# A change to a kernel

A Trainium2 kernel in raw Bass. Each change is traced through the code before it is run; then its result is given, and at the end why.

## The inputs

From the reference program:

~~~python
kernel_name = 'mk_vit_tower_postln_d1_tok_img768_r4_7d75a7'
~~~

The reference program's inputs, by name, type and shape:

~~~text
x: float32 [64, 3, 224, 224]
L0_tok_cls_token: float32 [1, 1, 192]
L0_tok_W: float32 [192, 6912]
L0_tok_b: float32 [192]
L0_attn_W_attn: float32 [192, 576]
L0_attn_b_attn: float32 [576]
L0_attn_W_proj: float32 [192, 192]
L0_attn_b_proj: float32 [192]
L0_ffn_ln1_g: float32 [192]
L0_ffn_ln1_b: float32 [192]
L0_ffn_qkv_w: float32 [576, 192]
L0_ffn_proj_w: float32 [192, 192]
L0_ffn_proj_b: float32 [192]
L0_ffn_ln2_g: float32 [192]
L0_ffn_ln2_b: float32 [192]
L0_ffn_gate_w: float32 [8, 192]
L0_ffn_gate_b: float32 [8]
L0_ffn_w1: float32 [8, 768, 192]
L0_ffn_b1: float32 [8, 768]
L0_ffn_w2: float32 [8, 192, 768]
L0_ffn_b2: float32 [8, 192]
~~~

## The kernel

This version passes the check below. Parts that the changes do not touch are left out, as marked.

~~~python
from contextlib import ExitStack
import numpy as np
import concourse.bass as bass
from concourse import mybir
F32 = mybir.dt.float32
I32 = mybir.dt.int32
ALU = mybir.AluOpType
ACT = mybir.ActivationFunctionType
AX_X = mybir.AxisListType.X
P = 128
BATCH, CHANNELS, SIDE = 64, 3, 224
IMGS = BATCH * CHANNELS
# ... lines 13 to 19 left out
DIM = 192
# ... lines 21 to 38 left out
EXPERTS, HIDDEN, TOPK = 8, 768, 2
# ... lines 40 to 42 left out
TT = -(-TOKENS // P)
TPAD = TT * P
TC = 3 * P
NC = TT // 3
MT = TOKENS * TOPK // P + EXPERTS - 1
SHARE_T = TT - 1
TAIL = TOKENS - SHARE_T * P
def constants():
# ... lines 51 to 94 left out
    return {"dft": dft, "rank_row": np.ascontiguousarray(rank_row), "swaps": swaps, "rank": rank, "causal": causal, "spread": spread, "own_v": own_v, "identity": np.eye(P, dtype=np.float32),
# ... lines 96 to 105 left out
def at_least(eng, sem, n):
    if not (isinstance(n, int) and n <= 0):
        eng.wait_ge(sem, n)
# ... lines 109 to 131 left out
BODY_G = 4
# ... lines 133 to 135 left out
def spectrum(nc, ctx, sem, xh, table, dft_in, power, w_tok, wt, wt_in, load_constants):
    sb = lambda name, shape, dt=F32: ctx.enter_context(nc.sbuf_tensor(name, shape, dt))
# ... lines 138 to 163 left out
    def program_sync(sp):
# ... lines 165 to 178 left out
        AHEAD = 2 * BODY_G
# ... lines 180 to 183 left out
        for p in range(PASSES - 1):
            first = PASS_ENDS[p] + AHEAD
# ... lines 186 to 207 left out
    def program_pool(pool):
        def fold_group(g, j):
            pool.wait_ge(img_in[j % Y_RING], g // Y_RING * 16 + 16)
            at_least(pool, dft1_done, (g - FOLD_RING + 1) * UPG)
            pool.tensor_tensor(fold[:, j % FOLD_RING, 0], img[:, j % Y_RING, 0], img[:, j % Y_RING, 1], ALU.add
                               ).then_inc(fold_done, 1)
        def sum_group(g, j):
            pool.wait_ge(sq_done, UPG * (g + 1))
            at_least(pool, root_done, g - SS_RING + 1)
            for s in range(2):
                last = pool.tensor_tensor(ss[:, j % SS_RING, s], uv[:, j % UV_RING, s, :, 0:FREQ],
                                          uv[:, j % UV_RING, 1 - s, :, FREQ:PAIR], ALU.add)
# ... lines 220 to 294 left out
    def program_vector(dve):
        def fold_columns(u, j):
# ... lines 297 to 299 left out
            for part, op in ((0, ALU.add), (1, ALU.subtract)):
# ... lines 301 to 307 left out
        def combine(u, j):
# ... lines 309 to 313 left out
            for part, op in ((0, ALU.subtract), (1, ALU.add)):
# ... lines 315 to 327 left out
def tokens_of_rings(nc, ctx, sem, rank_row, swaps, index_in, a, table, raw, wt, wt_in, x_all, spare, W, xT, spectrum_done):
    ps = W["psum"]
    sb = lambda name, shape, dt=F32: ctx.enter_context(nc.sbuf_tensor(name, shape, dt))
# ... lines 331 to 337 left out
    tok = x_all[:, 0:BINS // 2, :]
    batchT = sb("batchT", [KH + 1, 2, 2, P])
    in_x = x_all.rearrange("p t e -> p (t e)")
# ... lines 341 to 367 left out
    def program_sync(sp):
        spectrum_done(sp)
        for dst, src in ((ring_pos[:, :, :], a["ring_pos"]), (b_tok[:, :], a["b_tok"].to_broadcast([P, DIM])),
                         (cls[:, :], a["cls"].to_broadcast([BATCH, DIM])),
                         (cls_pos[:, :], a["cls_pos"].to_broadcast([BATCH, DIM]))):
# ... lines 373 to 415 left out
    def program_tensor(pe):
        pe.wait_ge(wt_in, 16 * CHANNELS)
        def turn(b, j):
# ... lines 419 to 426 left out
            for h in range(2):
                last = pe.transpose(ps[0:KH, 2, h * P:h * P + rows_of], source[:, h * KH:(h + 1) * KH],
                                    W["identity"][0:rows_of, 0:rows_of])
# ... lines 430 to 512 left out
    def program_vector(dve):
# ... lines 514 to 517 left out
        dve.tensor_tensor(cls[:, :], cls[:, :], cls_pos[:, :], ALU.add).then_inc(cls_set, 1)
        dve.tensor_tensor(ring_pos[:, :, :], ring_pos[:, :, :], b_tok[:, None, :].to_broadcast([P, BINS // 2, DIM]),
                          ALU.add).then_inc(adds_set, 1)
        dve.wait_ge(adds_set, 1)
        def finish(q, j):
            dve.wait_ge(points_used, (q + 1) * CHUNKS)
            dve.tensor_tensor(tok[:, bass.ds(q, 1), :], ps[:, j % 2, None, 0:DIM], ring_pos[:, bass.ds(q, 1), :], ALU.add
                              ).then_inc(tok_out, 1)
        def batch_k(b, h):
# ... lines 527 to 531 left out
            dve.tensor_tensor(by_position(k_own[:, h], first, count),
                              part[:, None, :, :].to_broadcast([KH, HPH, count, BATCH]),
                              W["own"][:, :, None, None].to_broadcast([KH, HPH, count, BATCH]), ALU.mult).then_inc(k_out, 1)
        def join_ends(t):
            at_least(dve, patch_stored[t % 2], t // 2 * 16)
            for e in range(2):
                dve.wait_ge(ends_scaled_done, 2 * t + e + 1)
                dve.scalar_tensor_tensor(
# ... lines 540 to 543 left out
                    op0=ALU.mult, op1=ALU.add).then_inc(patch_done, 1)
        def step(n, j, pair):
# ... lines 546 to 550 left out
            for half in range(2):
                kept = rows[:, j % RING, half, :].rearrange("p (d b) -> p d b", b=BATCH)
                other = scaled[:, j % SCALED, half, :].rearrange("p (d b) -> p d b", b=BATCH)
                last = dve.scalar_tensor_tensor(out=points[:, j % SWAPPED].rearrange("p c s h b -> p (c s) h b")[:, :, half, :],
                                                in0=kept, scalar=swaps[:, 1, bass.ds(2 * n + half, 1)], in1=other,
                                                op0=ALU.mult, op1=ALU.add)
# ... lines 557 to 572 left out
def busy_work(pe, W, bank, count):
    wide = bank.rearrange("p (r n) -> p r n", n=P)
    for _ in range(count):
        pe.matmul(wide, W["identity"], W["all_ones"][:, None, :].to_broadcast([P, 4, P]), start=True, stop=True)
# ... lines 577 to 605 left out
def inverse_root(pool, W, var, sem, done_before):
    pool.tensor_scalar(var, var, EPS, None, ALU.add).then_inc(sem, 1)
    pool.wait_ge(sem, done_before + 1)
    pool.tensor_tensor(var, var, W["minus_half"][:, :, None].to_broadcast([P, var.shape[1], 1]), ALU.pow
# ... lines 610 to 612 left out
        last = dve.bn_stats(st[:, t, :], x[:, t, :])
# ... lines 614 to 616 left out
        last = dve.bn_aggr(mv[:, t, :], st[:, t, :])
    last.then_inc(sem, 1)
def normalise(dve, c, x, mv, out, powed, sem):
    dve.wait_ge(powed, 2 * (c + 1))
    for t in range(c * 3, c * 3 + 3):
        last = dve.tensor_scalar(out[:, t, :], x[:, t, :], mv[:, t, 0:1], mv[:, t, 1:2], ALU.subtract, ALU.mult)
    last.then_inc(sem, 1)
def attention(sem, name, W, B, layer, raw, x_all, ready):
    S = lambda n: sem(f"{name}_{n}")
    psum = W["psum"]
# ... lines 627 to 629 left out
    xin = W["normed"] if L1 else x_all
    z = W["z"] if L1 else x_all
# ... lines 632 to 645 left out
        first, last = [min(BATCH, n * TC // SEQ) for n in (c, c + 1)]
# ... lines 647 to 677 left out
    def program_sync(sp):
        if not L1:
            ready(sp)
            for c in range(NC):
                full = min((c + 1) * 3, TOKENS // P)
                sp.dma_start(x_all[:, c * 3:full, :],
                             raw[c * TC:full * P, :].rearrange("(t p) e -> p t e", p=P)).then_inc(raw_in[c], 16)
            sp.dma_start(x_all[0:TAIL, TT - 1, :], raw[SHARE_T * P:TOKENS, :]).then_inc(raw_in[NC - 1], 16)
# ... lines 686 to 689 left out
    def program_pool(pool):
        pool.wait_ge(W["in"], W["in_n"])
        pool.wait_ge(W["fills_set"], 2)
        for c in range(NC if L1 else NC + 1):
# ... lines 694 to 699 left out
            if L1:
                pool.wait_ge(z_done, 3 * (c + 1))
                part = slice(c * 3, c * 3 + 3)
                pool.tensor_tensor(x_all[:, part, :], z[:, part, :], x_all[:, part, :], ALU.add).then_inc(twice, 1)
    def program_tensor(pe):
        pe.wait_ge(W["in"], W["in_n"])
        def x_transposes(c):
            pe.wait_ge(xin_done, c + 1)
            for h in range(2):
                at_least(pe, xT_done, 2 * c - 1 + h if c else 0)
                for i in range(3):
                    last = pe.transpose(psum[0:KH, X_BANK + h, i * P:(i + 1) * P], xin[:, c * 3 + i, h * KH:(h + 1) * KH],
                                        W["identity"])
# ... lines 713 to 757 left out
        def p_transposes(u):
            pe.wait_ge(exped, u + 1)
            at_least(pe, pT_done, u)
            for n in range(LANES):
                last = pe.transpose(psum[0:HS, TURN_BANK, n * P:(n + 1) * P],
                                    s[:, u % 4, n * HPH:(n + 1) * HPH, :].rearrange("p h t -> p (h t)"), W["identity"])
# ... lines 764 to 776 left out
        def o_transposes(u):
# ... lines 778 to 780 left out
            for n in range(LANES):
                last = pe.transpose(psum[0:KH, BACK_BANK, n * P:(n + 1) * P],
                                    o[:, u % 2, n * HPH:(n + 1) * HPH, :].rearrange("p h d -> p (h d)"), W["identity"])
# ... lines 784 to 794 left out
        def t_transposes(c):
            pe.wait_ge(normed, c + 1)
            at_least(pe, tT_done, 2 * c)
            for h in range(2):
                for i in range(3):
                    last = pe.transpose(psum[0:KH, h, i * P:(i + 1) * P],
                                        W["normed"][:, c * 3 + i, h * KH:(h + 1) * KH], W["identity"])
# ... lines 802 to 830 left out
    def program_scalar(act):
# ... lines 832 to 873 left out
        if L1:
            for c in range(NC):
                act.wait_ge(t_tr, c + 1)
                for h in range(2):
                    act.activation(W["tT"][:, h, c * TC:(c + 1) * TC], psum[0:KH, h, 0:TC], ACT.Identity,
                                   scale=W["g2"][:, h:h + 1], bias=W["b2"][:, h:h + 1]).then_inc(tT_done, 1)
# ... lines 880 to 889 left out
    def program_vector(dve):
        dve.wait_ge(W["in"], W["in_n"])
        def place_k(c):
            first, last_img = images_of(c)
            n = (last_img - first) * SEQ
            for h in range(2):
                dve.wait_ge(qk_mm, c * 4 + 3 + h)
                dve.tensor_tensor(k_own[:, h, :, first * SEQ:last_img * SEQ],
                                  psum[0:KH, QK_BANK[2 + h], None, 0:n].to_broadcast([KH, HPH, n]),
                                  W["own"][:, :, None].to_broadcast([KH, HPH, n]), ALU.mult).then_inc(k_dve, 1)
# ... lines 900 to 903 left out
        def mask_and_max(u):
            dve.wait_ge(sc_mm, u + 1)
            at_least(dve, p_tr, u - 3)
            scores = psum[:, SCORE_BANK, 0:2 * HEADS * SEQ].rearrange("p (h t) -> p h t", t=SEQ)
            if not L1:
                dve.tensor_tensor(s[:, u % 4], scores, W["causal"][:, None, :].to_broadcast([P, 2 * HEADS, SEQ]), ALU.add
                                  ).then_inc(maxed, 1)
                dve.wait_ge(maxed, marks * u + 1)
                scores = s[:, u % 4]
            dve.tensor_reduce(mx[:, u, :], scores, AX_X, ALU.max).then_inc(maxed, 1)
            dve.wait_ge(maxed, marks * (u + 1))
            dve.tensor_tensor(s[:, u % 4], scores, mx[:, u, :, None].to_broadcast([P, 2 * HEADS, SEQ]), ALU.subtract
                              ).then_inc(less, 1)
        def sums(u):
            dve.wait_ge(exped, u + 1)
            dve.tensor_reduce(rs[:, u, :], s[:, u % 4], AX_X, ALU.add).then_inc(summed, 1)
            dve.wait_ge(summed, 2 * u + 1)
            dve.reciprocal(rs[:, u, :], rs[:, u, :]).then_inc(summed, 1)
        def share_out(u):
            dve.wait_ge(av, u + 1)
            dve.wait_ge(summed, 2 * (u + 1))
            at_least(dve, o_tr, u - 1)
            dve.tensor_tensor(o[:, u % 2], psum[:, VALUE_BANK, 0:2 * DIM].rearrange("p (h d) -> p h d", d=HEAD),
                              rs[:, u, :, None].to_broadcast([P, 2 * HEADS, HEAD]), ALU.mult).then_inc(o_done, 1)
        def place_v(u):
            dve.wait_ge(own_mm, u + 1)
            for r in range(0, LANES, 2):
                last = dve.tensor_tensor(v_own[u // (G // 2)][:, u % (G // 2), r:r + 2],
                                         psum[0:HS, OWN_BANK + r:OWN_BANK + r + 2, 0:2 * DIM].rearrange(
                                             "p r (g e) -> p r g e", g=2),
                                         W["own_v"][:, None, None, :].to_broadcast([HS, 2, 2, DIM]), ALU.mult)
            last.then_inc(v_done, 1)
        by_units([(1, mask_and_max), (2, sums), (1, place_v), (3, share_out)])
        for c in range(NC + 1 if L1 else NC + 2):
            if c < NC:
                if not L1:
                    dve.wait_ge(raw_in[c], 32 if c == NC - 1 else 16)
                for t in range(c * 3, c * 3 + 3):
                    dve.wait_ge(proj, t + 1)
                    dve.tensor_tensor(z[:, t, :], psum[:, OUT_BANK + t % 4, 0:DIM], x_all[:, t, :], ALU.add
                                      ).then_inc(z_done, 1)
                dve.wait_ge(z_done, 3 * (c + 1))
                statistics(dve, c, z, st, mv, stat1)
            if 1 <= c <= NC:
                normalise(dve, c - 1, z, mv, W["normed"] if L1 else x_all, pow1, normed)
                if not L1:
                    dve.wait_ge(normed, c)
                    statistics(dve, c - 1, x_all, B["st_next"], B["mv_next"], stat0)
            if not L1 and c >= 2:
                normalise(dve, c - 2, x_all, B["mv_next"], W["normed"], pow0, xin_done)
        dve.wait_ge(normed, NC)
    def done(eng):
        eng.wait_ge(normed, NC)
        if L1:
            eng.wait_ge(tT_done, 2 * NC)
            eng.wait_ge(twice, NC)
    return program_sync, program_pool, program_tensor, program_scalar, program_vector, done
def experts(nc, ctx, sem, W, x_all, rows_n, acc, out, attention_done):
    sb = lambda n, shape, dt=F32: ctx.enter_context(nc.sbuf_tensor(f"moe_{n}", shape, dt))
    S = lambda n: sem(f"moe_{n}")
    w1, normed = W["w1_buf"], W["normed"]
    w2 = W["w2_buf"]
    rowin = sb("rowin", [P, 4, 2 * P])
    rowT = sb("rowT", [P, 2, 2, P])
    w1_now = sb("w1_now", [P, 2, W1_COLS])
    hT = W["z"].rearrange("p t e -> p (t e)")[:, 0:2 * HIDDEN].rearrange("p (r n) -> p r n", r=2)
    y = sb("y", [P, 4, DIM])
    logits = sb("logits", [P, TT, EXPERTS])
    top = sb("top", [P, TT, 8])
    topi = sb("topi", [P, TT, 8], mybir.dt.uint32)
    topf = sb("topf", [P, TT, TOPK])
    e21 = sb("e21", [P, TT])
    den = sb("den", [P, TT])
    share = sb("share", [P, TT, TOPK])
    pick = sb("pick", [P, TOPK, TT, EXPERTS])
    cw = sb("cw", [P, TT, EXPERTS])
    cwT = sb("cwT", [EXPERTS, TPAD])
    both = sb("both", [P, TT + 1, EXPERTS])
    count = sb("count", [P, EXPERTS])
    over = sb("over", [P, EXPERTS, TT])
    tiles = sb("tiles", [P, EXPERTS])
    upto = sb("upto", [P, EXPERTS, EXPERTS])
    end = sb("end", [P, EXPERTS])
# ... lines 987 to 992 stand in the diff
    at_f = sb("at_f", [P, 2, TOPK * TT])
    at_lane = W["tT_all"].rearrange("p a n -> p (a n)").rearrange("p (n m) -> p n m", m=P)
    at_tile = sb("at_tile", [P, TOPK * TT, MT])
    sent = sb("sent", [P, TOPK * TT, 2, MT])
    unused = sb("unused", [P, MT])
    source = sb("source", [P, MT], I32)
    target = sb("target", [P, MT], I32)
    slot_share = sb("slot_share", [P, MT])
    past = sb("past", [1, MT, EXPERTS])
    tile_f = sb("tile_f", [1, MT])
    tile_expert = sb("tile_expert", [1, MT], I32)
    st = sb("st", [P, TT, 6])
    mv = sb("mv", [P, TT, 2])
    psum = W["psum"]
    w2_in, route_mm, route, e_done, counted, slot_done = (
        S("w2_in"), S("route_mm"), S("route"), S("e_done"), S("counted"), S("slot"))
    row_in, x_tr, rowT_done, w1_set, h_mm, g_done, y_mm, y_done = (
        [S(f"row_in{i}") for i in range(4)], S("x_tr"), S("rowT"), S("w1_set"), S("h_mm"), S("g_done"),
        S("y_mm"), S("y"))
    marked, found, rows_known, base_stored, added = S("marked"), S("found"), S("rows_known"), S("base_stored"), S("added")
    back_in = [S(f"back_in{c}") for c in range(NC)]
# ... lines 1014 to 1020 stand in the diff
        lags = max(lag for lag, _ in parts)
        def step(n, j):
            for lag, f in parts:
                if not isinstance(n, int) or lag <= n < MT + lag:
                    f(n - lag, (j - lag) % U)
        first = 2 * U
        pipeline(eng, step, first, [(first, MT, U)], MT + lags)
    def expert_of(i, engine):
        return nc.values_load(tile_expert[0:1, bass.ds(i, 1)], engines=[engine], min_val=0, max_val=EXPERTS - 1,
                              skip_runtime_bounds_check_because="the table is clamped to the last expert")
    def program_sync(sp):
        attention_done(sp)
        for e in range(0, EXPERTS, 2):
            sp.dma_start(w2[:, e:e + 2], W["w2"][e * HT:(e + 2) * HT].rearrange("(e m) p n -> p e m n", m=HT)
                         ).then_inc(w2_in, 16)
        def by_chunks(c):
            full = min((c + 1) * 3, SHARE_T)
            return slice(c * TC, full * P), slice(c * 3, full)
        sp.wait_ge(W["fills_set"], 1)
        sp.dma_start(acc[TOKENS:TOKENS + P, :], W["zeros"]).then_inc(base_stored, 16)
        for c in range(NC):
            sp.wait_ge(biased, 3 * (c + 1))
            rows, tiles_of = by_chunks(c)
            sp.dma_start(acc[rows, :].rearrange("(t p) e -> p t e", p=P), x_all[:, tiles_of, :]).then_inc(base_stored, 16)
        sp.dma_start(acc[SHARE_T * P:TOKENS, :], x_all[0:TAIL, SHARE_T, :]).then_inc(base_stored, 16)
        sp.wait_ge(added, 16 * MT)
        for c in range(NC):
            rows, tiles_of = by_chunks(c)
            sp.dma_start(x_all[:, tiles_of, :], acc[rows, :].rearrange("(t p) e -> p t e", p=P)).then_inc(back_in[c], 16)
        sp.dma_start(x_all[0:TAIL, SHARE_T, :], acc[SHARE_T * P:TOKENS, :]).then_inc(back_in[NC - 1], 16)
        flat = out.rearrange("b s e -> (b s) e")
        for c in range(NC):
            sp.wait_ge(final, c + 1)
            full = min((c + 1) * 3, SHARE_T)
            sp.dma_start(flat[c * TC:full * P, :].rearrange("(t p) e -> p t e", p=P), normed[:, c * 3:full, :]
                         ).then_inc(out_done, 16)
        sp.dma_start(flat[SHARE_T * P:TOKENS, :], normed[0:TAIL, SHARE_T, :]).then_inc(out_done, 16)
        sp.wait_ge(out_done, 16 * (NC + 1))
    def program_pool(pool):
        pool.wait_ge(W["rows_stored"], STORED)
        pool.wait_ge(rows_known, 1)
        def fetch(i):
            at_least(pool, x_tr, i - 3)
            pool.indirect_dma_start(out=rowin[:, i % 4, :], out_offset=None, in_=rows_n,
                                    in_offset=bass.IndirectOffsetOnAxis(ap=source[:, i, None], axis=0)
                                    ).then_inc(row_in[i % 4], 16)
        def add(i):
            pool.wait_ge(y_done, i + 1)
            if i == 0:
                pool.wait_ge(rows_known, 2)
                pool.wait_ge(base_stored, 16 * (NC + 2))
            else:
                pool.wait_ge(added, 16 * i)
            pool.indirect_dma_start(out=acc, out_offset=bass.IndirectOffsetOnAxis(ap=target[:, i, None], axis=0),
                                    in_=y[:, i % 4, :], in_offset=None, compute_op=ALU.add).then_inc(added, 16)
        for i in range(MT + AHEAD):
            if i < MT:
                fetch(i)
            if i >= AHEAD:
                add(i - AHEAD)
        for c in range(NC):
            pool.wait_ge(stat, 2 * (c + 1))
            inverse_root(pool, W, mv[:, c * 3:c * 3 + 3, 1:2], powed, 2 * c)
    def program_tensor(pe):
        attention_done(pe)
        pe.wait_ge(W["in"], W["in_n"])
        pe.wait_ge(counted, 1)
        pe.matmul(psum[:, 1, 0:(TT + 1) * EXPERTS], W["before"], both[:, :, :].rearrange("p t e -> p (t e)"),
                  start=True, stop=False)
        for ahead in range(TT):
            later = TT - ahead
            last = pe.matmul(psum[:, 1, (ahead + 1) * EXPERTS:(TT + 1) * EXPERTS].rearrange("p (t e) -> p t e", t=later),
# ... lines 1093 to 1113 stand in the diff
        def row_transposes(i, j):
            pe.wait_ge(row_in[j], i // 4 * 16 + 16)
            at_least(pe, rowT_done, 2 * i)
            pe.transpose(psum[:, 0, 0:P], rowin[:, j, 0:P], W["identity"])
            last = pe.transpose(psum[:, 0, P:2 * P], rowin[:, j, P:2 * P], W["identity"])
            last.then_inc(x_tr, 1)
        def hidden(i, j):
            pe.wait_ge(rowT_done, 2 * (i + 1))
            pe.wait_ge(w1_set, i + 1)
            at_least(pe, g_done, 2 * (i - 1))
            def block_of(m):
                return psum[:, 1 + j % 2 * 2 + m % 2, m // 2 * P:(m // 2 + 1) * P]
            for m in range(HT):
                pe.matmul(block_of(m), w1_now[:, j % 2, m * P:(m + 1) * P], rowT[:, j % 2, 0, :], start=(m < 2), stop=False)
            for m in range(HT):
                part = slice(m % 2 * REST, (m % 2 + 1) * REST)
                last = pe.matmul(block_of(m), w1_now[part, j % 2, HIDDEN + m // 2 * P:HIDDEN + (m // 2 + 1) * P],
                                 rowT[part, j % 2, 1, :], start=False, stop=(m >= HT - 2))
                if m >= HT - 2:
                    last.then_inc(h_mm, 1)
        def results(i, j):
            e = expert_of(i, mybir.EngineType.PE)
            pe.wait_ge(g_done, 2 * (i + 1))
            at_least(pe, y_done, i - 1)
            for m in range(HT):
                last = pe.matmul(psum[:, 6 + j % 2, 0:DIM], hT[:, j % 2, m * P:(m + 1) * P],
                                 w2[:, bass.ds(e, 1), m, :].rearrange("p a n -> p (a n)"),
                                 start=(m == 0), stop=(m == HT - 1))
            last.then_inc(y_mm, 1)
        by_tiles(pe, [(0, row_transposes), (1, hidden), (2, results)])
    def program_scalar(act):
        act.wait_ge(route, 3)
        act.activation(e21[:, :], e21[:, :], ACT.Exp).then_inc(e_done, 1)
        act.wait_ge(cw_tr, 1)
        for b in range(3):
            n = min(4, TT - 4 * b) * P
            act.activation(cwT[:, b * 4 * P:b * 4 * P + n], psum[0:EXPERTS, 3 + b, 0:n], ACT.Copy).then_inc(cwT_done, 1)
        def copy_rowT(i, j):
            act.wait_ge(x_tr, i + 1)
            at_least(act, h_mm, 2 * (i - 1))
            for k in range(2):
                act.activation(rowT[:, j % 2, k, :], psum[:, 0, k * P:(k + 1) * P], ACT.Identity,
                               scale=W["g2_rows"][:, k:k + 1], bias=W["be2_rows"][:, k:k + 1]).then_inc(rowT_done, 1)
        def gelu(i, j):
            at_least(act, y_mm, i - 1)
            act.wait_ge(h_mm, 2 * (i + 1))
            for m in range(HT):
                last = act.activation(hT[:, j % 2, m * P:(m + 1) * P],
                                      psum[:, 1 + j % 2 * 2 + m % 2, m // 2 * P:(m // 2 + 1) * P], ACT.Gelu,
                                      bias=w1_now[:, j % 2, W1_COLS - HT + m, None])
                if m % 3 == 2:
                    last.then_inc(g_done, 1)
        by_tiles(act, [(0, copy_rowT), (1, gelu)])
    def program_vector(dve):
        attention_done(dve)
        dve.wait_ge(W["in"], W["in_n"])
        c = Chain(dve, route, ROUTE_MARKS)
        c.begin(0)
        dve.wait_ge(W["logits_mm"], NC)
        c.did(dve.tensor_tensor(logits[:, :, :], psum[:, 2, 0:TT * EXPERTS].rearrange("p (t e) -> p t e", t=TT),
                                W["gate_b"][:, None, :].to_broadcast([P, TT, EXPERTS]), ALU.add))
        c.wait()
        for t in range(TT):
            last = dve.max(top[:, t, :], logits[:, t, :])
        c.did(last)
        c.wait()
        c.did(dve.tensor_tensor(e21[:, :], top[:, :, 1], top[:, :, 0], ALU.subtract))
        for t in range(TT):
            last = dve.max_index(topi[:, t, :], top[:, t, :], logits[:, t, :])
        c.did(last)
        c.wait()
        c.did(dve.tensor_copy(topf[:, :, :], topi[:, :, 0:TOPK]))
        c.wait()
        for k in range(TOPK):
            last = dve.tensor_tensor(pick[:, k], W["iota"][:, None, 0:EXPERTS].to_broadcast([P, TT, EXPERTS]),
                                     topf[:, :, k, None].to_broadcast([P, TT, EXPERTS]), ALU.is_equal)
        c.did(last)
        c.wait()
        c.did(dve.tensor_tensor(both[:, 0:TT, :], pick[:, 0], pick[:, 1], ALU.add))
        c.wait()
        dve.memset(both[:, TT, :], 0.0)
        dve.memset(both[TAIL:P, SHARE_T, :], 0.0).then_inc(counted, 1)
        dve.wait_ge(e_done, 1)
        c.did(dve.tensor_scalar(den[:, :], e21[:, :], 1.0, None, ALU.add))
        c.wait()
        c.did(dve.reciprocal(share[:, :, 0], den[:, :]))
        c.wait()
# ... lines 1201 to 1206 stand in the diff
        c.did(dve.tensor_tensor(over[:, :, :], count[:, :, None].to_broadcast([P, EXPERTS, TT]),
                                W["multiples"][:, None, :].to_broadcast([P, EXPERTS, TT]), ALU.is_gt))
        c.wait()
        c.did(dve.tensor_reduce(tiles[:, :], over[:, :, :], AX_X, ALU.add))
        c.wait()
        c.did(dve.tensor_tensor(upto[:, :, :], tiles[:, None, :].to_broadcast([P, EXPERTS, EXPERTS]), W["not_past"],
                                ALU.mult))
        c.wait()
        c.did(dve.tensor_reduce(end[:, :], upto[:, :, :], AX_X, ALU.add))
        c.wait()
        dve.tensor_tensor(start[:, :], end[:, :], tiles[:, :], ALU.subtract).then_inc(sh, 1)
        dve.tensor_tensor(past[:, :, :], end[0:1, None, :].to_broadcast([1, MT, EXPERTS]),
                          W["iota"][0:1, 0:MT, None].to_broadcast([1, MT, EXPERTS]), ALU.is_le).then_inc(sh, 1)
        dve.wait_ge(sh, 2)
        dve.tensor_reduce(tile_f[:, :], past[:, :, :], AX_X, ALU.add).then_inc(sh, 1)
        dve.scalar_tensor_tensor(out=place[:, :, :], in0=start[:, None, :].to_broadcast([P, TT, EXPERTS]),
                                 scalar=float(P), in1=psum[:, 1, 0:TT * EXPERTS].rearrange("p (t e) -> p t e", t=TT),
                                 op0=ALU.mult, op1=ALU.add).then_inc(sh, 1)
        dve.wait_ge(sh, 4)
        dve.tensor_scalar(tile_f[:, :], tile_f[:, :], float(EXPERTS - 1), None, ALU.min).then_inc(sh, 1)
        for k in range(TOPK):
            dve.tensor_tensor(picked[:, k], pick[:, k], place[:, :, :], ALU.mult).then_inc(sh, 1)
        dve.wait_ge(sh, 5 + TOPK)
        dve.tensor_reduce(slot_f[:, :, :], picked[:, :, :, :], AX_X, ALU.add).then_inc(sh, 1)
        dve.wait_ge(sh, 6 + TOPK)
        c.did(dve.tensor_copy(slot[:, :, :], slot_f[:, :, :]))
        c.wait()
        dve.sem_inc(slot_done, 1)
        slots = slot.rearrange("p k t -> p (k t)")
        dve.tensor_scalar(at_i[:, 0, :], slots, P - 1, None, ALU.bitwise_and).then_inc(ah, 1)
        dve.tensor_scalar(at_i[:, 1, :], slots, 7, None, ALU.logical_shift_right).then_inc(ah, 1)
        dve.wait_ge(ah, 2)
        dve.tensor_copy(at_f[:, :, :], at_i[:, :, :]).then_inc(ah, 1)
        dve.wait_ge(ah, 3)
        N = TOPK * TT
        dve.tensor_tensor(at_tile[:, :, :], W["iota"][:, None, 0:MT].to_broadcast([P, N, MT]),
                          at_f[:, 1, :, None].to_broadcast([P, N, MT]), ALU.is_equal).then_inc(ah, 1)
        dve.tensor_tensor(at_lane[:, :, :], W["lanes"][:, None, :].to_broadcast([P, N, P]),
                          at_f[:, 0, :, None].to_broadcast([P, N, P]), ALU.is_equal).then_inc(marked, 1)
        dve.wait_ge(ah, 4)
        dve.wait_ge(share_set, 1)
        tiles_at = at_tile.rearrange("p (k t) m -> p k t m", k=TOPK)
        sent_of = sent.rearrange("p (k t) a m -> p k t a m", k=TOPK)
        for k in range(TOPK):
            last = dve.tensor_tensor(sent_of[:, k, :, 0, :], tiles_at[:, k],
                                     W["token_no"][:, :, None].to_broadcast([P, TT, MT]), ALU.mult)
        last.then_inc(marked, 1)
        for k in range(TOPK):
            last = dve.tensor_tensor(sent_of[:, k, :, 1, :], tiles_at[:, k],
                                     share[:, :, k, None].to_broadcast([P, TT, MT]), ALU.mult)
# ... lines 1257 to 1267 stand in the diff
        dve.tensor_copy(slot_share[:, :], psum[:, 2, MT:2 * MT]).then_inc(ah, 1)
# ... lines 1269 to 1277 stand in the diff
            e = expert_of(i, mybir.EngineType.DVE)
            at_least(dve, g_done, 2 * (i - 1))
            dve.tensor_copy(w1_now[:, j % 2, None, :], w1[:, bass.ds(e, 1), :]).then_inc(w1_set, 1)
        def copy_y(i, j):
            dve.wait_ge(y_mm, i + 1)
            at_least(dve, added, 16 * (i - 3))
            dve.tensor_scalar(y[:, j, :], psum[:, 6 + j % 2, 0:DIM], slot_share[:, bass.ds(i, 1)], None, ALU.mult
                              ).then_inc(y_done, 1)
        by_tiles(dve, [(0, place_w1), (2, copy_y)])
        for c in range(NC + 1):
            if c < NC:
                dve.wait_ge(back_in[c], 32 if c == NC - 1 else 16)
                statistics(dve, c, x_all, st, mv, stat)
            if c >= 1:
                normalise(dve, c - 1, x_all, mv, normed, powed, final)
    sh, ah, share_set = S("sh"), S("ah"), S("share_set")
    return program_sync, program_pool, program_tensor, program_scalar, program_vector
INPUTS = ["dft", "rank_row", "swaps", "ring_pos", "cls_pos", "causal", "spread", "own_v", "identity", "own", "before", "all_ones", "iota",
          "lanes", "spare_row", "token_no", "multiples", "not_past", "x", "cls", "w_tok", "b_tok",
          "wqk0", "wv0", "bqk0", "bv0", "wp0", "bp0", "wqk1", "wv1", "wp1", "bp1",
          "g1", "be1", "g2", "be2", "gate", "gate_b", "w1", "w2", "b2", "g2_rows", "be2_rows"]
def build(nc, a, out):
    dram = lambda name, rows, cols: nc.dram_tensor(name, (rows, cols), F32, kind="Internal").ap()
    table = dram("power_table", ROWS, RECORD)
    raw = dram("ring_tokens", TOKENS, DIM)
    rows_n = dram("normed_rows", TOKENS, 2 * P)
    acc = dram("result_rows", TOKENS + P, DIM)
    with ExitStack() as ctx:
        sem = lambda name: ctx.enter_context(nc.semaphore(name))
        rank_row = ctx.enter_context(nc.sbuf_tensor("rank_row", list(a["rank_row"].shape), I32))
        swaps = ctx.enter_context(nc.sbuf_tensor("swaps", list(a["swaps"].shape), F32))
        index_in, wt_in = sem("index_in"), sem("wt_in")
        power = ctx.enter_context(nc.sbuf_tensor("power", [P, R_BUFS, FREQ * 2 * BATCH], F32))
        again = power[:].rearrange("p u n -> p (u n)")
        K_SIZE = HEADS * TOKENS
        W1_SIZE, W2_SIZE = EXPERTS * W1_COLS, EXPERTS * HT * DIM
        WT_SIZE = CHANNELS * 2 * CHUNKS * DIM
        WT_AT = R_BUFS * FREQ * 2 * BATCH - WT_SIZE
        k_own = again[0:KH, 0:K_SIZE].rearrange("p (a h t) -> p a h t", a=2, t=TOKENS)
        wt = again[:, WT_AT:].rearrange("p (c s k e) -> p c s k e", c=CHANNELS, s=2, e=DIM)
        w1_buf = again[:, 0:W1_SIZE].rearrange("p (e n) -> p e n", e=EXPERTS)
        w2_buf = again[:, K_SIZE:K_SIZE + W2_SIZE].rearrange("p (e m n) -> p e m n", e=EXPERTS, m=HT)
        sb = lambda n, shape, dt=F32: ctx.enter_context(nc.sbuf_tensor(n, shape, dt))
        fills_set, pads_set, loaded, w1_in = sem("fills_set"), sem("pads_set"), sem("loaded"), sem("w1_in")
        loads = []
        def constant(name, shape, *, source=None, broadcast=False):
            buf = sb(f"c_{name}", shape)
            src = a[source or name]
            loads.append((buf[:], src.to_broadcast(shape) if broadcast else src))
            return buf[:]
        shared = {}
        for name, shape in (("identity", [P, P]), ("own", [KH, HPH]), ("before", [P, P]), ("all_ones", [P, P]),
                            ("iota", [P, MT]), ("lanes", [P, P]), ("spare_row", [P, 1]), ("token_no", [P, TT]), ("multiples", [P, TT]), ("not_past", [P, EXPERTS, EXPERTS]),
                            ("causal", [P, SEQ]), ("spread", [P, HS]), ("own_v", [HS, DIM])):
            shared[name] = constant(name, shape)
        layers = []
        for l in range(2):
            w = {}
            for n, rows, cols in (("wqk", KH + 1 - l, 2 * DIM), ("wv", KH + 1 - l, DIM), ("wp", KH + 1, DIM)):
                w[n] = sb(f"c_{n}{l}", [rows, 2, cols])[:]
                loads.append((w[n][0:KH], a[f"{n}{l}"].rearrange("(h p) e -> p h e", h=2)))
            loads.append((w["wp"][KH:KH + 1, 1, :], a[f"bp{l}"]))
            layers.append(w)
        loads.append((layers[0]["wqk"][KH:KH + 1, 1, :], a["bqk0"]))
        loads.append((layers[0]["wv"][KH:KH + 1, 1, :], a["bv0"]))
        for key, name in (("g1", "g1"), ("b1", "be1"), ("g2", "g2"), ("b2", "be2")):
            layers[1][key] = constant(name, [KH, 2])
        layers[1]["gate"] = sb("c_gate", [KH, 2, EXPERTS])[:]
        loads.append((layers[1]["gate"], a["gate"].rearrange("(h p) e -> p h e", h=2)))
        moe = dict(gate_b=constant("gate_b", [P, EXPERTS], broadcast=True), b2=constant("b2", [EXPERTS, DIM]),
                   g2_rows=constant("g2_rows", [P, 2]), be2_rows=constant("be2_rows", [P, 2]))
        def load_constants(sp):
            for dst, src in loads:
                sp.dma_start(dst, src).then_inc(loaded, 16)
        with ExitStack() as first:
            *spec, stored, root_done = spectrum(nc, first, sem, a["x"], table, a["dft"], power, a["w_tok"], wt, wt_in,
                                                load_constants)
        def spectrum_done(eng):
            eng.wait_ge(root_done, GROUPS)
            for s in stored[:-1]:
                eng.wait_ge(s, STORES)
            eng.wait_ge(stored[-1], 32)
        psum = ctx.enter_context(nc.psum_tensor("psum", [P, 8, 512], F32))
        minus_half = sb("minus_half", [P, 1])
        zeros = sb("zeros", [P, DIM])
        x_all = sb("x_all", [P, TT, DIM])
        tT_all = sb("tT", [P, 2, TPAD])
        xT, q = sb("xT", [KH + 1, 2, BATCH * LANE]), sb("q", [KH, 2, TPAD])
        shared.update(psum=psum, minus_half=minus_half[:, :], fills_set=fills_set, pads_set=pads_set,
# ... lines 1367 to 1369 left out
        shared["in"], shared["in_n"] = loaded, 16 * len(loads)
        for w in layers + [moe]:
            w.update(shared)
        moe.update(w2=a["w2"], w2_buf=w2_buf, zeros=zeros[:, :])
        with ExitStack() as second:
            rings = tokens_of_rings(nc, second, sem, rank_row, swaps, index_in, a, table, raw, wt, wt_in, x_all, again[:, K_SIZE:WT_AT], layers[0], xT,
# ... lines 1376 to 1380 left out
        att0 = attention(sem, "a0", layers[0], bufs, 0, raw, x_all, rings_done)
        att1 = attention(sem, "a1", layers[1], bufs, 1, raw, x_all, att0[-1])
        moe_p = experts(nc, ctx, sem, moe, x_all, rows_n, acc, out, att1[-1])
# ... lines 1384 to 1421 left out
        def _(dve):
# ... lines 1423 to 1428 left out
            dve.memset(x_all[TAIL:P, TT - 1, :], 0.0).then_inc(pads_set, 1)
# ... lines 1430 to 1434 left out
def kernel(**inputs):
# ... lines 1436 to 1446 left out
    arrays = dict(
# ... lines 1448 to 1459 left out
        w2=i["L0_ffn_w2"].transpose(0, 2, 1).reshape(EXPERTS * HT, P, DIM), b2=i["L0_ffn_b2"])
# ... lines 1461 to 1469 left out
~~~

## The check

Each version is built for the chip and then run in the instruction-level simulator with its race detector on. The run must end, and the outputs must be finite and agree with the reference within bounds. A version can fail by a data race, a semaphore race, a deadlock, NaN or inf, wrong values, a read of memory that it has not written, or a refusal by the build. The simulator fills memory that was never written with NaN and refuses most reads of bytes that still belong to an earlier tile.

## Change 1, to the kernel above

~~~diff
--- before.py
+++ after.py
@@ -987,6 +987,7 @@
     start = sb("start", [P, EXPERTS])
     place = sb("place", [P, TT, EXPERTS])
     picked = sb("picked", [P, TOPK, TT, EXPERTS])
+    shared = sb("shared", [P, TOPK, TT, EXPERTS])
     slot_f = sb("slot_f", [P, TOPK, TT])
     slot = sb("slot", [P, TOPK, TT], I32)
     at_i = sb("at_i", [P, 2, TOPK * TT], I32)
@@ -1014,7 +1015,8 @@
     cw_set, cw_tr, cwT_done, b2_mm, biased = S("cw_set"), S("cw_tr"), S("cwT"), S("b2_mm"), S("biased")
     stat, powed, final, out_done = S("stat"), S("pow"), S("final"), S("out")
     STORED = 16 * (2 * NC + 2)
-    AHEAD = 3
+    AHEAD = 5
+    BIAS_BANK = (6, 7, 0, 5, 4)
     U = 4
     ROUTE_MARKS = 16
     def by_tiles(eng, parts):
@@ -1093,21 +1095,19 @@
                              W["all_ones"], both[:, ahead, None, :].to_broadcast([P, later, EXPERTS]),
                              start=False, stop=(ahead == TT - 1))
         last.then_inc(route_mm, 1)
+        pe.wait_ge(cw_set, 1)
+        for t in range(TT):
+            last = pe.transpose(psum[0:EXPERTS, 3 + t // 4, t % 4 * P:(t % 4 + 1) * P], cw[:, t, :], W["identity"])
+        last.then_inc(cw_tr, 1)
+        pe.wait_ge(cwT_done, 3)
+        for t in range(TT):
+            pe.matmul(psum[:, BIAS_BANK[t // 2], t % 2 * DIM:(t % 2 + 1) * DIM], cwT[:, t * P:(t + 1) * P], W["b2"],
+                      start=True, stop=True).then_inc(b2_mm, 1)
         pe.wait_ge(marked, 3)
         for n in range(TOPK * TT):
             last = pe.matmul(psum[:, 2, 0:2 * MT], at_lane[:, n, :], sent[:, n].rearrange("p a m -> p (a m)"),
                              start=(n == 0), stop=(n == TOPK * TT - 1))
         last.then_inc(found, 1)
-        pe.wait_ge(cw_set, 1)
-        for t in range(TT):
-            last = pe.transpose(psum[0:EXPERTS, 3 + t // 4, t % 4 * P:(t % 4 + 1) * P], cw[:, t, :], W["identity"])
-        last.then_inc(cw_tr, 1)
-        for t in range(TT):
-            if t == 0:
-                pe.wait_ge(cwT_done, 3)
-            at_least(pe, biased, t - 1)
-            pe.matmul(psum[:, 6 + t % 2, 0:DIM], cwT[:, t * P:(t + 1) * P], W["b2"], start=True, stop=True
-                      ).then_inc(b2_mm, 1)
         pe.wait_ge(biased, TT)
         pe.wait_ge(w2_in, 16 * EXPERTS // 2)
         pe.wait_ge(slot_done, 2)
@@ -1201,6 +1201,12 @@
         c.did(dve.tensor_tensor(share[:, :, 1], e21[:, :], share[:, :, 0], ALU.mult))
         c.wait()
         dve.memset(share[TAIL:P, SHARE_T, :], 0.0).then_inc(share_set, 1)
+        dve.wait_ge(share_set, 1)
+        for k in range(TOPK):
+            dve.tensor_tensor(shared[:, k], pick[:, k], share[:, :, k, None].to_broadcast([P, TT, EXPERTS]),
+                              ALU.mult).then_inc(share_set, 1)
+        dve.wait_ge(share_set, 1 + TOPK)
+        dve.tensor_tensor(cw[:, :, :], shared[:, 0], shared[:, 1], ALU.add).then_inc(cw_set, 1)
         dve.wait_ge(route_mm, 1)
         c.did(dve.tensor_copy(count[:, :], psum[:, 1, TT * EXPERTS:(TT + 1) * EXPERTS]))
         c.wait()
@@ -1257,11 +1263,10 @@
         last.then_inc(marked, 1)
         dve.tensor_copy(tile_expert[:, :], tile_f[:, :]).then_inc(slot_done, 1)
         c.end()
-        for k in range(TOPK):
-            dve.tensor_tensor(picked[:, k], pick[:, k], share[:, :, k, None].to_broadcast([P, TT, EXPERTS]),
-                              ALU.mult).then_inc(sh, 1)
-        dve.wait_ge(sh, 6 + 2 * TOPK)
-        dve.tensor_tensor(cw[:, :, :], picked[:, 0], picked[:, 1], ALU.add).then_inc(cw_set, 1)
+        for t in range(TT):
+            dve.wait_ge(b2_mm, t + 1)
+            dve.tensor_tensor(x_all[:, t, :], psum[:, BIAS_BANK[t // 2], t % 2 * DIM:(t % 2 + 1) * DIM], x_all[:, t, :],
+                              ALU.add).then_inc(biased, 1)
         dve.wait_ge(found, 1)
         dve.tensor_scalar(source[:, :], psum[:, 2, 0:MT], -1.0, 0.0, ALU.add, ALU.max).then_inc(rows_known, 1)
         dve.tensor_scalar(unused[:, :], psum[:, 2, 0:MT], 0.0, W["spare_row"], ALU.is_equal, ALU.mult).then_inc(ah, 1)
@@ -1269,9 +1274,6 @@
         dve.wait_ge(ah, 6)
         dve.scalar_tensor_tensor(out=target[:, :], in0=psum[:, 2, 0:MT], scalar=-1.0, in1=unused[:, :],
                                  op0=ALU.add, op1=ALU.add).then_inc(rows_known, 1)
-        for t in range(TT):
-            dve.wait_ge(b2_mm, t + 1)
-            dve.tensor_tensor(x_all[:, t, :], psum[:, 6 + t % 2, 0:DIM], x_all[:, t, :], ALU.add).then_inc(biased, 1)
         dve.wait_ge(slot_done, 2)
         dve.wait_ge(W["w1_in"], 16 * EXPERTS)
         def place_w1(i, j):
~~~

### Trace

1. The hunks, in order.
   - Hunk 1 adds SBUF `shared` [P, TOPK, TT, EXPERTS].
   - Hunk 2 sets `AHEAD` from 3 to 5 and adds `BIAS_BANK = (6, 7, 0, 5, 4)`.
   - Hunk 3 (PE) moves the `cw` transposes (banks 3 to 5) and the bias matmuls ahead of the `marked` wait. The matmuls go from banks 6/7 to `BIAS_BANK[t // 2]`, two tiles per bank, and the `biased` wait between them goes.
   - Hunk 4 (DVE) computes `cw` early through `shared`, with `share_set` rising to 3.
   - Hunk 5 removes the old `cw` block on `picked`/`sh` and places the bias adds before `found`.
   - Hunk 6 removes the old bias adds.

2. Sizes. The TT line reads `-(-TOKENS // P)`, and the TOKENS definition is left out. `NC = TT // 3` with chunks of three makes TT a multiple of 3. Five bank entries cover TT up to 10, and `cwT` uses `3 + t // 4` with three copies, so TT is 9. NC is then 3 and `SHARE_T` 8. `BIAS_BANK[8 // 2]` is entry 4, in range. A pair needs 2 * 192 = 384 fp32 columns, within 512, so no matmul crosses a bank.

3. `shared`. Its growth is 2 * 9 * 8 * 4 = 576 bytes per partition. The total cannot be formed from the printed lines. The name is local to `experts`, becomes `moe_shared`, and does not hide the dict in `build`, which arrives as `W`. Both halves are written by the k loop before `dve.wait_ge(share_set, 1 + TOPK)`, and `cw` is read on PE after `cw_set` 1.

4. Early `cw` inputs. `pick` was completed under `c.wait()` before `both`. `share[:, :, 0]` and `[:, :, 1]` each have a `c.wait()`, and the tail memset is covered by `dve.wait_ge(share_set, 1)`. The later `dve.wait_ge(share_set, 1)` before `sent` is already met at 3, and all of that semaphore's increments come from DVE in order. The product values equal the old ones.

5. `sh` after the removal. `start` 1, `past` 2, `tile_f` 3, `place` 4, minimum 5, `picked` 6 and 7, `slot_f` 8. The waits are 2, 4, 7 and 8. The removed wait at 10 guarded only the removed block. `ah` still reaches 6 with `unused` and `slot_share`, before `dve.wait_ge(ah, 6)`.

6. Does the new PE order deadlock? PE issues `route_mm`, then waits `cw_set` 1. DVE gives that after `e_done`, which ACT gives after `route` 3; none of those needs a later PE instruction. ACT answers `cw_tr` with three `cwT_done`. The bias matmuls no longer wait for DVE. DVE reaches `marked` 3 before its first `b2_mm` wait, and PE then issues `found`. No cycle.

7. Bank reuse against earlier readers. Banks 5 and 4 hold transposed `cw`; ACT's copies are complete at `pe.wait_ge(cwT_done, 3)`. Banks 6, 7 and 0 were used by attention. `attention_done(pe)` waits `normed` NC, `tT_done` 2*NC and `twice` NC, which follow the DVE and ACT readers. DVE still reads bank 1 for `count` and `place`, and bank 1 is not in the tuple. Later writers of banks 0, 4, 6 and 7 come after `pe.wait_ge(biased, TT)`.

8. `AHEAD` 5 with a ring of four. Does `fetch(4)` overwrite a live row slot? `at_least(pool, x_tr, i - 3)` makes it wait for `x_tr` 1, the transposes of tile 0, which themselves waited on `row_in[0]`. `fetch(5)` waits `x_tr` 2 before `add(0)` is issued. PE's transposes 0 and 1 need only `row_in` and `rowT_done`. In the middle, `fetch(i+5)` needs transposes through i+1. PE reaches those after `results(i-2)`, which needs `copy_y(i-4)`, which needs adds through i-8; Pool has already issued adds through i-1. At the end, i up to MT+4 gives `add(MT-1)`. The ring of `y` is guarded by `added` on DVE, independent of `AHEAD`. No overwrite and no cycle.

9. Does the bias loop keep PE and DVE out of one bank? PE's trips: t=0 writes bank 6 columns 0:192 and raises `b2_mm` to 1; t=1 writes bank 6 columns 192:384 and raises it to 2; t=2 and 3 use bank 7; t=4 and 5 bank 0; t=6 and 7 bank 5; t=8 bank 4. DVE's trip t=0 has `dve.wait_ge(b2_mm, t + 1)`, that is 1, then reads `psum[:, BIAS_BANK[0], 0:192]`. Nothing in that wait covers the matmul of t=1 into the same bank and the same quadrants.

10. Could another line order them? Before the bias loop DVE waits on `route_mm`, issued ahead of these matmuls, and on its own `sh`, `ah`, `share_set` and chain. `found`, which follows all the bias matmuls on PE, is awaited only after the bias loop. In the reverse direction, `at_least(pe, biased, t - 1)` was removed and PE waits on nothing between t=0 and t=1. The old form alternated banks 6 and 7, so a reader of t and the writer of t+1 never met. The same gap exists for pairs (2,3), (4,5) and (6,7).

11. Does it matter with disjoint columns? The Trainium skill's PSUM page says a TensorE write and a VectorE read in one bank and quadrant collide even at disjoint columns, and that guarding must go by bank. `start=True` on t=1 clears written-bits only, so the data of t=0 survives; wrong sums do not arise in themselves.

12. Timing could hide it. After `cw`, DVE has about twenty operations, including `at_lane` with 18 * 128 = 2304 elements per partition. Meanwhile PE does nine transposes, ACT three copies, and PE nine fp32 matmuls. The two lengths are comparable, and no semaphore makes DVE the later. A detector that goes by order reports the pair; one that goes by overlap in time may not.

13. Weighing. Buffers, counts, rings and deadlock all close. The one open access is DVE's read of bank 6 for t=0 against PE's write of t=1, unordered both ways and repeated in three more banks. The forecast is a PSUM bank conflict, reported as a data race. The main chance of a pass is that PE has finished every bias matmul before DVE arrives.

Verdict before the run: it fails with a data race (chance of passing: 42 in 100).

### Result

The version failed with a data race.

~~~text
PsumBankConflict: PSUM bank conflict (core 0): DVE READ(psum) and the earlier PE WRITE(psum) both use PSUM bank 6, partitions 0-31, and nothing orders them: the earlier instruction is PE instruction #2485 and engine DVE is only synchronized with PE instructions through #2484.
Prior Instruction I-3561 :  PE Matmult out=[dt.float32@psum_set+3264:[[4096, 128], [1, 192]]] in=[dt.float32@c_b2_set:[[192, 8], [1, 192]], dt.float32@moe_cwT_set+128:[[1152, 8], [1, 128]]] start_tensor_calc=True stop_tensor_calc=True tile_size=(32, 128) tile_position=(0, 0)  update:S[moe_b2_mm]++1
Current Instruction I-7099 : DVE TensorTensor wait:S[moe_b2_mm]>=1 out=[dt.float32@x_all_set:[[1728, 128], [1, 192]]] in=[dt.float32@psum_set+3072:[[4096, 128], [1, 192]], dt.float32@x_all_set:[[1728, 128], [1, 192]]] op=AluOpType.add  update:S[moe_biased]++1
~~~

## Trying a fix

Step 9 found this: PE #2485 is the t=1 matmul (`psum_set+3264`, bank 6), while DVE's t=0 add waits only `moe_b2_mm` >= 1, reached by #2484. Each reader must wait for its pair's last matmul, capped at `TT`, which also mends banks 7, 0 and 5.

~~~diff
--- before.py
+++ after.py
@@ -1265,5 +1265,5 @@
         c.end()
         for t in range(TT):
-            dve.wait_ge(b2_mm, t + 1)
+            dve.wait_ge(b2_mm, min(TT, t // 2 * 2 + 2))
             dve.tensor_tensor(x_all[:, t, :], psum[:, BIAS_BANK[t // 2], t % 2 * DIM:(t % 2 + 1) * DIM], x_all[:, t, :],
                               ALU.add).then_inc(biased, 1)
~~~

The waits become 2, 2, 4, 4, 6, 6, 8, 8 and 9, so every matmul into a bank is complete before DVE reads it. The cap matches the nine increments, and PE issues all nine without waiting for `biased`, so no cycle arises. The patch takes no space. The remaining risk is a second fault in the longer fetch lead of `AHEAD = 5`, or an earlier reader of banks 0, 4 or 5 in left-out attention lines; both look covered. Chance of passing: 91 in 100.

The patched version passed the check.

The run confirms that the raised wait clears the bank conflict in the simulator; the patched version was not run on a chip. The patch cures the fault at the reader. It gives up only the overlap of an even tile's add with its partner's matmul; the new banks and `AHEAD = 5` stay. The forecast's "both look covered" rests partly on left-out attention lines. Raising `b2_mm` only on each bank's last matmul, with the waits recounted, is another place to mend.

## Why change 1 failed

The rule that decides is the one in the Trainium skill's PSUM page: a TensorE write and a VectorE read must be kept apart by bank and quadrant, and the hardware does not arbitrate. Before the change, `6 + t % 2` kept neighbours apart and `at_least(pe, biased, t - 1)` held the matmul of t+2 until the add of t was done. On a chip an overlap in time would raise `PSUM_COLLISION` and can return wrong data (not run).

The trace in hindsight. The forecast was right. Step 9 decided it, with step 10 excluding any other ordering and step 11 giving the bank rule. Recounted: TT is 9 (`moe_cwT` row 1152 = 9*128), `sh` ends at 8, `ah` reaches 6, and `fetch(i+5)` needs `x_tr` of i+2. The result settles step 12's doubt: the checker goes by order ("nothing orders them"). Step 2 inferred TT without the left-out definition, and step 7's account of attention's use of banks 6, 7 and 0 rested partly on left-out lines; the patched version shows the space, the bank reuse and the `AHEAD` of 5 acceptable to the same check.

To carry over. When a change packs two matmul outputs into the same quadrants of one PSUM bank, order each read there against every matmul into them, not just the one that writes the columns read: the reader may wait for the matmul, or the matmul for the reader. Check too whether a removed back-wait on the writer was what kept the two engines apart.
